# A change to a kernel

A Trainium2 kernel in raw Bass. Each change is traced through the code before it is run; then its result is given, and at the end why.

## The inputs

From the reference program:

~~~python
kernel_name = 'mk_gnn_resnorm_d2_gnn_r8_43d098'
~~~

The reference program's inputs, by name, type and shape:

~~~text
x: float32 [6250, 128]
src: int32 [100000]
dst: int32 [100000]
edge_attr_64: float32 [100000, 64]
edge_weight: float32 [100000]
L0_gnn_Wm: float32 [257, 128]
L0_gnn_bm: float32 [128]
L0_gnn_W1: float32 [256, 128]
L0_gnn_b1: float32 [128]
L0_gnn_W2: float32 [128, 128]
L0_gnn_b2: float32 [128]
L1_gnn_node_att_W: float32 [3, 128, 128]
L1_gnn_rel_att_W: float32 [3, 128, 128]
L1_gnn_rel_att_W1: float32 [3, 64, 128]
L1_gnn_rel_att_b1: float32 [3, 128]
L1_gnn_rel_att_W2: float32 [3, 128]
L1_gnn_rel_att_b2: float32 [3]
L1_gnn_node_fc_W: float32 [128, 128]
L1_gnn_node_fc_b: float32 [128]
L1_gnn_edge_fc_W: float32 [64, 64]
L1_gnn_edge_fc_b: float32 [64]
L1_gnn_out_fc_W: float32 [256, 128]
L1_gnn_out_fc_b: float32 [128]
L1_gnn_gate_W: float32 [128, 1]
L1_gnn_gate_b: float32 [1]
~~~

## The kernel

This version passes the check below. Parts that the changes do not touch are left out, as marked.

~~~python
from collections import namedtuple
from contextlib import ExitStack
import concourse.bass as bass
from concourse import mybir
F32 = mybir.dt.float32
I32 = mybir.dt.int32
BF16 = mybir.dt.bfloat16
F32R = mybir.dt.float32r
ALU = mybir.AluOpType
ACT = mybir.ActivationFunctionType
X = mybir.AxisListType.X
P = 128
# ... lines 13 to 15 left out
W = 32
JC = 8
JP = JC * P
# ... lines 19 to 28 left out
BIG = float(2.0 ** 100)
# ... lines 30 to 45 left out
    def add(self, ins):
        self.n += 1
        ins.then_inc(self.sem, 1)
        return self.n
    def wait(self, n=None):
# ... lines 51 to 70 left out
def tensors(nc, ctx):
# ... lines 72 to 75 left out
    t["ident"], t["shift"] = t["shift_ident"][:, 1:1 + P], t["shift_ident"][:, 0:P]
# ... lines 77 to 84 left out
    t["tile_of_job"] = sb("tile_of_job", [P, JC], I32)
# ... lines 86 to 92 left out
    t["banks"] = ctx.enter_context(nc.psum_tensor("banks", [P, 8, 512], F32))
# ... lines 94 to 97 left out
class Carve:
    def __init__(self, region):
        self.region, self.at = region, 0
    def __call__(self, cols, dt=F32, parts=P):
        words = cols if dt in (F32, I32) else -(-cols // 2)
        ap = self.region[0:parts, self.at:self.at + words]
# ... lines 104 to 106 left out
class RunsInput:
    def __init__(self, nc, ctx, new_sems, t):
# ... lines 109 to 112 left out
        self.ca = ca = region(nc, ctx, "b_region", 8190)
# ... lines 114 to 118 left out
        self.weT, self.w1, self.be = ca(2 * DE, parts=DE), ca(M * P, parts=DE), ca(1, parts=DE)
# ... lines 120 to 125 left out
        self.att, self.rel = ow(M * P), ow(M * P)
# ... lines 127 to 141 left out
    def load_out_weights(self, sp, i):
        for to, src in ((self.att.rearrange("p (m f) -> p m f", m=M), i["attT"].rearrange("m j d -> j m d")),
                        (self.rel.rearrange("p (m f) -> p m f", m=M), i["relT"].rearrange("m j d -> j m d")),
# ... lines 145 to 154 left out
def phase_tables(nc, new_sems, t, i, d, runs, block):
# ... lines 156 to 162 left out
    cb, ca = Carve(planes), Carve(planes)
# ... lines 164 to 176 left out
    tj = ca(JC)
    ws = ca(P)
    turned = [ca(G4) for _ in range(2)]
    bank = t["psum"]
    ident, ones = t["ident"], ca(P)
# ... lines 182 to 184 left out
    def _(pool):
# ... lines 186 to 190 left out
        c.add(nc.gpsimd.affine_select(out=ident[:, :], in_=ident[:, :], compare_op=ALU.not_equal, fill=1.0,
                                      base=0, pattern=[[-1, P]], channel_multiplier=1))
        c.add(nc.gpsimd.affine_select(out=upper, in_=ones, compare_op=ALU.is_gt, fill=0.0,
                                      base=0, pattern=[[1, P]], channel_multiplier=-1))
# ... lines 195 to 240 left out
    def starts_marked(dve, c):
        c.link(nc.vector.tensor_tensor(rec[:, :, ST:ST + P], dI, prevI, ALU.not_equal))
    def tiles_ends(dve, c):
        c.link(nc.vector.scalar_tensor_tensor(real, dd, float(PAD_DST), dd, ALU.is_lt, ALU.mult))
        c.link(nc.vector.reduce_max(km, real, X))
    def windows_counted(dve, c):
# ... lines 247 to 252 left out
        c.add(nc.vector.tensor_tensor_scan(kcum[:, 1:TC], ones[:, 0:TC - 1], km[:, 0:TC - 1], 0.0,
                                           ALU.mult, ALU.add))
# ... lines 255 to 273 left out
    def tiles_of_jobs(dve, c, k):
        c.link(nc.vector.tensor_scalar(cmp, srow, number[:, k:k + 1], 0.0, ALU.is_le, ALU.add,
                                       accum_out=tj[:, k:k + 1]))
        if k == JC - 1:
# ... lines 278 to 297 left out
    def start_rows(pe):
        pe.wait_ge(ch, CH_NIT)
        for k in range(TC):
            last = nc.tensor.matmul(bank[1 + k // 4][:, k % 4 * P:k % 4 * P + P],
                                    rec[:, k, START:START + 1].to_broadcast([P, P]), ident[:, :],
                                    start=True, stop=True)
        last.then_inc(peR, 1)
    def raw_turned(pe, g):
# ... lines 306 to 310 left out
        for j in range(GJ):
            last = nc.tensor.transpose(bank[4 + g % 2][:, j * P:(j + 1) * P], runs.rows[:, g, j, :], ident[:, :])
# ... lines 313 to 350 left out
CH_REC = CH_KM + 3 + 1
CH_NIT = CH_REC + 3
CH_ROWS = CH_NIT + 2
CH_TJ = CH_ROWS + JC + 1
def group_bases(nc, ring, eng_type, q, count=GJ):
    at = q % NG * GJ
    _, v = nc.values_load_multi_w_load_instructions(
        ring[0:1, at:at + count], engines=[eng_type], min_val=0, max_val=N,
        skip_runtime_bounds_check_because="the table's entries are held to at most N when it is made")
    return v
def iterations(eng, t):
    return eng.value_load(t["nit"][0:1, 0:1], min_val=MINIT, max_val=MAXIT)
def iterations_but_one(eng, t):
    return eng.value_load(t["nit"][0:1, 1:2], min_val=MINIT - 1, max_val=MAXIT - 1)
def gather_rows(nc, pool, t, table, idx, rows, idx_ready, rows_used, rows_turned, weights_turned, gathered, after_first,
                products_done, scored, spread):
    def gathers(q, part=range(GJ)):
        hold(pool)
        for j in part:
            s = q * GJ + j
            pool.indirect_dma_start(rows[:, s, :], None, table,
                                    bass.IndirectOffsetOnAxis(idx[:, s:s + 1], 0)).then_inc(gathered[q], 16)
    pool.wait_ge(idx_ready, NG)
    for q in range(NG):
        if q in PRODUCTS_BY:
            pool.wait_ge(products_done, PRODUCTS_BY[q])
        if q in TURNED_BY:
            pool.wait_ge(rows_turned, TURNED_BY[q] + NG)
        gathers(q)
        if q == 0:
            after_first()
    rest = iterations_but_one(pool, t)
    with pool.Fori(0, rest) as it:
        for q in range(NG):
            pool.wait_ge(rows_turned, it * NG + (NG + q - LAG + 1 + NG))
            pool.wait_ge(idx_ready, it * NG + (NG + q + 1))
            pool.wait_ge(rows_used, it * NG + (NG + q + 1))
            gathers(q, range(0, GJ // 2))
            pool.wait_ge(weights_turned, it * NG + (NG + q - LAGW + 1 + NG))
            gathers(q, range(GJ // 2, GJ))
    for q in range(TAIL):
        pool.wait_ge(idx_ready, rest * NG + (NG + q + 1))
        pool.wait_ge(rows_used, rest * NG + (NG + q + 1))
        gathers(q)
RG = 6
LAG = 3
PRODUCTS_BY = {2: 4, 3: 8, 4: 13}
TURNED_BY = {5: 1, 6: 2, 7: 3}
LAGW = 6
ST16 = 16
LASTST = 4
HB = 3
STEPS = 3
LEASH = 4
LOOKS_FROM = 12
NE = 8
NEC = -(-PG // NE)
UNITS = PG // 2
UC = NE // 2
assert PG == 2 * UNITS and NE == 2 * UC
MARK_AT, SEL_AT, COUNT_AT, STEP = 16, 14, 21, 2
SHIFT_AT, HAS_AT = 114, 119
PART_PE, PART_DVE, PART_STEP = 118, 122, 5
CHAIN_AT, PREFIX_AT, NUMBER_AT, START_AT, ROWS_AT, OUT_WEIGHTS_AT, TILES_AT = 3, 8, 9, 10, 11, 12, 12
NC4 = -(-NBLK // 4)
def widths(c):
# ... lines 417 to 423 stand in the diff
    return (t["acc"][:, 2:5, :].rearrange("p a b -> p (a b)")[:, JOB_AT:JOB_AT + JC * TW]
            .rearrange("p (a b) -> p a b", a=JC))
def phase_runs(nc, new_sems, t, i, d, runs, tables, jr, block):
    with ExitStack() as ctx:
        (pre, pre2, ch, ex, flg, hse, tm, ra, dt, gc, ohd, sel, cnt, has, fxi, fxd, enT, enc, enb,
         hr, hrc, gd, h1, h1c, h2, h2d, xbd, owp, owc, ows) = new_sems(*["b_" + n for n in (
                "fold_product", "fold_copied", "chain", "extra_chain", "flag_rows",
                "setup_done", "mlp_product", "relu_done", "dots_done", "gates_copied", "owner_marked",
                "owner_rows", "owner_counted", "counts_shifted", "fix_index", "fix_done",
                "end_turned", "end_scanned", "end_turned_back", "has_rows", "has_copied", "part_done", "hidden",
                "hidden_copied", "hidden_out", "hidden_out_taken", "x_biased", "out_product", "out_copied",
                "out_stored")])
        fg, fsc = new_sems.kept("b_fix_gathered", "b_fix_stored")
        job = jobs_of(t)
        ld, wld, xl, owl, gat = (runs.edges_loaded, runs.weights_loaded, runs.x_loaded, runs.out_weights_loaded, runs.gathered)
        hst = new_sems(*[f"b_runs_stored{s}" for s in range(HB)])
        eld = new_sems("b_even_features_loaded", "b_odd_features_loaded")
        gst = new_sems(*[f"b_gates_stored{s}" for s in range(2)])
        ca, cb, rows, H = runs.ca, runs.cb, runs.rows, runs.H
        other = Carve(t["gate_col"][:, :, :].rearrange("p a b -> p (a b)"))
        stepped = t["psum"][0][:, 0:STEPS * P].rearrange("p (s f) -> p s f", f=P)
        wwp = t["psum"][0][:, STEPS * P:(STEPS + 1) * P]
        rt = [[c(2 * G4) for _ in range(M)] for c in (cb, other)]
        wgt, rst, dF = runs.wgt, runs.rst, ca(EP + 1)
        dI = rst.bitcast(I32)
        ea = cb(2 * UC * G4).rearrange("p (s e) -> p s e", s=2 * UC)
        gout = [cb(G4) for _ in range(2)]
        wf, w2m = ca(M * P), ca(M * W)
        weT, w1, be, b1, w2, wwb, sideI = runs.weT, runs.w1, runs.be, runs.b1, runs.w2, runs.wwb, runs.sideI
        bf = ca(M)
        side = ca(4)
        mine = ca(NBLK), ca(NBLK)
        later = ca(P)
        oh = [ca(P) for _ in range(2)]
        scr = ca(EP)
        cp = ca(2 * NBLK).rearrange("p (a b) -> p a b", a=2)
        cross, pen, single, fix = ca(1), ca(1), ca(1), ca(1)
        fixI = ca(1, I32)
        penrow, crossrow = ca(P), ca(P)
        total, prev = ca(NBLK), ca(NBLK)
        ctot, inn, fixrows, fixed = ca(P), ca(P), ca(P), ca(P)
        wd, w1a, w1b, w2n, bm, hb1, b2r = runs.wd, runs.w1a, runs.w1b, runs.w2n, runs.bm, runs.hb1, runs.b2r
        nhb1 = ca(1)
        hrep, G = cb(G4), cb(G4)
        att, rel, o1, o2, wout = runs.att, runs.rel, runs.o1, runs.o2, runs.wout
        xT = t["hT"]
        negH1 = t["acc"][:, 0, :]
        xb = t["acc"][:, 1, 0:NP].rearrange("p (b f) -> p b f", f=P)
        bank, banks = t["psum"], t["banks"]
        ident = t["ident"]
        two = lambda k, a, z: banks[:, k:k + 2, a:z]
        halves = lambda ap: ap.rearrange("p (h e) -> p h e", h=2)
        LASTR = 2 * EP
        def all_stored(s):
            n = len(range(s, EP // ST16, HB))
            return 16 * (n + LASTST - 1 if (EP // ST16 - 1) % HB == s else n)
        def s_done(k):
            return 2 * k if k else 1
        def r_done(k):
            return 2 * k + 3 if k < EP - 1 else LASTR
        @block.gpsimd
        def _(pool):
            for g in range(RAW, PG):
                if g >= RG:
                    pool.wait_ge(ch, s_done(GJ * (g - RG) + GJ - 1))
                u = g // 2
                for j in range(GJ):
                    if u > LEASH and (g % 2, j) == (0, 0):
                        pool.wait_ge(dt, u - 3 if u >= LOOKS_FROM else u - LEASH)
                    if u >= LOOKS_FROM and (g % 2, j) == (0, 2):
                        pool.wait_ge(tm, M * u - 5)
                    if u >= LOOKS_FROM and (g % 2, j) == (1, 1):
                        pool.wait_ge(tm, M * u - 3)
                    if u >= LOOKS_FROM and (g % 2, j) == (1, 3):
                        pool.wait_ge(dt, u - 2)
                    runs.gather(pool, d["B"], g, j)
            pool.wait_ge(tables.ch, CH_TJ)
            pool.wait_ge(tables.stt, 16)
            pool.wait_ge(tm, M * UNITS)
            def gather_jobs(a, z):
                for k in range(a, z):
                    pool.indirect_dma_start(job[:, k, :], None, d["tiles"],
                                            bass.IndirectOffsetOnAxis(t["tile_of_job"][:, k:k + 1], 0)).then_inc(jr, 16)
            gather_jobs(0, EARLY_JOBS)
            pool.wait_ge(fxi, 1)
            for s in range(HB):
# ... lines 510 to 519 stand in the diff
            for b in range(EP // ST16):
                s = b % HB
                steps = ST16 if b < EP // ST16 - 1 else ST16 // LASTST
                for a in range(0, ST16, steps):
                    sp.wait_ge(ch, r_done(ST16 * b + a + steps - 1))
                    sp.dma_start(d["runs"][0:EC, :].rearrange("(p k) f -> p k f", p=P)
                                 [:, ST16 * b + a:ST16 * b + a + steps, :],
                                 H[:, s * ST16 + a:s * ST16 + a + steps, :]).then_inc(hst[s], 16)
                if b == 2:
                    tables.store_tiles(sp)
                if b == 3:
                    sp.wait_ge(owc, 1)
                    sp.dma_start(d["wout"], wout).then_inc(ows, 16)
                if b == X_AT:
                    sp.wait_ge(runs.tables_stored, 2 * 16)
                    sp.wait_ge(tables.stt, 16)
                    sp.wait_ge(tables.ch, CH_TJ)
                    sp.wait_ge(ows, 16)
                if X_AT <= b < X_AT + NC4:
                    c = b - X_AT
                    z, n = widths(c)
                    sp.dma_start(xb[:, 4 * c:4 * c + z, :].rearrange("p b f -> p (b f)"), i["xrow"][:, c * G4:c * G4 + n]
                                 ).then_inc(xl, 16)
            for s in range(HB):
                sp.wait_ge(hst[s], all_stored(s))
            sp.wait_ge(xl, X_LOADS * 16)
        @block.tensor
        def _(pe):
            tables.b_products(pe)
            pe.wait_ge(wld, 8 * 16)
            nc.tensor.matmul(bank[0][:, 0:M * P], weT, w1, start=True, stop=True)
            for m in range(M):
                last = nc.tensor.matmul(bank[1][:, m:m + 1], w1[:, m * P:(m + 1) * P], be, start=True, stop=True)
            last.then_inc(pre, 1)
            pe.wait_ge(flg, 1)
            nc.tensor.matmul(bank[2][:, 0:P], cross.to_broadcast([P, P]), ident[:, :], start=True, stop=True)
            nc.tensor.matmul(bank[2][:, P:2 * P], pen.to_broadcast([P, P]), ident[:, :], start=True, stop=True
                             ).then_inc(pre, 1)
            tables.raw_turned(pe, 0)
            for g in range(RAW):
                if g + 1 < RAW:
                    tables.raw_turned(pe, g + 1)
                tables.raw_products(pe, g)
            pe.wait_ge(runs.raw_ready, RAW)
            pe.wait_ge(pre2, 1)
            def out_weights():
                pe.wait_ge(owl, 4 * 16)
                pe.wait_ge(tables.ch, CH_ROWS)
                for k in range(M):
                    nc.tensor.matmul(bank[2][:, 0:P], att[:, k * P:(k + 1) * P], o1, start=(k == 0), stop=(k == M - 1))
                for m in range(M):
                    last = nc.tensor.matmul(bank[2][:, (1 + m) * P:(2 + m) * P], rel[:, m * P:(m + 1) * P], o2,
                                            start=True, stop=True)
                last.then_inc(owp, 1)
            def mlp(u):
                pe.wait_ge(eld[u // UC % 2], 16 * (u // UC // 2 + 1))
                for m in range(M):
                    n = M * u + m
                    if n >= 2:
                        pe.wait_ge(ra, n - 1)
                    for h in range(2):
                        last = nc.tensor.matmul(bank[4 + n % 2 * 2 + h][:, :],
                                                wf[h * DE:(h + 1) * DE, m * P:(m + 1) * P],
                                                ea[h * DE:(h + 1) * DE, u % (2 * UC), :], start=True, stop=True)
                    last.then_inc(tm, 1)
            def dots(u):
                pe.wait_ge(ra, 3 * (u + 1))
# ... lines 587 to 609 left out
            def shifted_counts():
# ... lines 611 to 613 left out
                nc.tensor.matmul(bank[1][0:1, 2 * NBLK:4 * NBLK], ident[:, P - 1:P], cp, start=True, stop=True
                                 ).then_inc(has, 1)
            def node_part(c):
# ... lines 617 to 623 left out
                for k in range(z):
                    nc.tensor.matmul(bank[2][:, k * P:(k + 1) * P],
                                     t["has_n"][:, 4 * c + k:4 * c + k + 1].to_broadcast([P, P]), ident[:, :],
# ... lines 627 to 660 left out
            nc.tensor.transpose(bank[0][:, 0:P], H[:, (EP - 1) % (HB * ST16), :], ident[:, :]).then_inc(enT, 1)
            pe.wait_ge(enc, 1)
            nc.tensor.transpose(bank[1][:, 0:P], inn, ident[:, :]).then_inc(enb, 1)
# ... lines 664 to 721 left out
        def _(dve):
# ... lines 723 to 733 left out
            c.add(nc.vector.tensor_tensor(rst[:, 1:EP], dF[:, 1:EP], dF[:, 0:EP - 1], ALU.not_equal))
            c.link(nc.vector.memset(rst[:, 0:1], 1.0))
            c.add(nc.vector.tensor_tensor(pen, cross, single, ALU.mult))
            c.add(nc.vector.tensor_scalar(scr, dF[:, 0:EP], dF[:, 0:1], 0.0, ALU.is_equal, ALU.add, accum_out=fix))
            c.link(nc.vector.tensor_scalar(rst, rst, -BIG, None, ALU.mult))
            nc.vector.scalar_tensor_tensor(fixI, t["iota_c"][:, 0:1], float(EP), fix, ALU.mult, ALU.add
# ... lines 740 to 749 left out
            c.add(nc.vector.tensor_scalar(nhb1, hb1, -1.0, None, ALU.mult))
            c.link(nc.vector.tensor_scalar(total, t["iota_c"][:, :], t["iota_c"][:, 0:1], None, ALU.subtract))
            c.link(nc.vector.memset(side[0:1, 0:1], -1.0))
            for n in range(2):
                c.add(nc.vector.tensor_scalar(mine[n], total, side[:, 2 * n:2 * n + 1], -1.0, ALU.subtract, ALU.mult))
            dve.wait_ge(pre, 2)
            c.add(nc.vector.tensor_scalar(crossrow, bank[2][:, 0:P], 1.0, BIG, ALU.subtract, ALU.mult))
            c.link(nc.vector.tensor_scalar(penrow, bank[2][:, P:2 * P], 1.0, BIG, ALU.subtract, ALU.mult))
            nc.vector.memset(scr[:, 0:1], 0.0).then_inc(pre2, 1)
            def extra(g):
# ... lines 760 to 779 left out
                if TILES_AT <= g < TILES_AT + JC:
# ... lines 781 to 790 left out
            def step(k):
# ... lines 792 to 795 left out
                    dve.wait_ge(gat[s], 64 * (k // (GJ * RG) + 1))
                nc.vector.scalar_tensor_tensor(stepped[:, k % STEPS, :], wwp, wgt[:, k:k + 1], rows[:, s, j, :],
                                               ALU.mult, ALU.add).then_inc(ch, 1)
            def run(k):
                if k % ST16 == 0 and k >= HB * ST16:
                    b = k // ST16
                    dve.wait_ge(hst[b % HB], 16 * (b // HB))
                dve.wait_ge(ch, 2 * k + 1)
                n = HB * ST16
                nc.vector.scalar_tensor_tensor(H[:, k % n, :], H[:, (k - 1) % n, :], rst[:, k:k + 1],
                                               stepped[:, k % STEPS, :], ALU.add, ALU.max).then_inc(ch, 1)
            def mark_owner(b):
                if b >= 2:
                    dve.wait_ge(sel, b - 1)
                c.link(nc.vector.tensor_scalar(later, t["iota_r"][:, :], mine[1][:, b:b + 1], None, ALU.is_lt))
                nc.vector.scalar_tensor_tensor(oh[b % 2], t["iota_r"][:, :], mine[0][:, b:b + 1], later,
                                               ALU.is_ge, ALU.mult).then_inc(ohd, 1)
            def count(b):
                dve.wait_ge(sel, b + 1)
                c.add(nc.vector.tensor_copy(cp[:, 0, b:b + 1], bank[2][:, EP // 2:EP // 2 + 1]))
                nc.vector.tensor_scalar(scr.rearrange("p (h e) -> p h e", h=2), two(1, 0, EP // 2),
                                        t["iota_c"][:, b:b + 1], 0.0, ALU.is_le, ALU.add,
                                        accum_out=cp[:, 1, b:b + 1]).then_inc(cnt, 1)
            def has_edges():
                dve.wait_ge(cnt, NBLK)
                dve.wait_ge(has, 1)
                c.link(nc.vector.scalar_tensor_tensor(total, cp[:, 0, :], float(EP), cp[:, 1, :], ALU.mult, ALU.add))
                turned = bank[1][:, 0:4 * NBLK].rearrange("p (n a b) -> p n a b", n=2, a=2)
                c.link(nc.vector.tensor_copy(cp, turned[:, 0, :, :]))
                c.link(nc.vector.tensor_tensor(cp[0:1, :, 1:NBLK], cp[0:1, :, 1:NBLK], turned[0:1, 1, :, 0:NBLK - 1],
                                               ALU.add))
                c.link(nc.vector.scalar_tensor_tensor(prev, cp[:, 0, :], float(EP), cp[:, 1, :], ALU.mult, ALU.add))
                c.link(nc.vector.tensor_tensor(t["has_n"][:, :], total, prev, ALU.is_gt))
                nc.vector.scalar_tensor_tensor(total, total, -float(1 + EC), t["has_n"][:, :], ALU.add, ALU.mult
                                               ).then_inc(has, 1)
                dve.wait_ge(has, 2)
                c.link(nc.vector.tensor_scalar(t["end_idx"][:, :], total, float(EC), None, ALU.add))
            def part_of_dst(k):
                z, n = widths(k)
                dve.wait_ge(hrc, k + 1)
                if k:
                    dve.wait_ge(h1, k)
                nc.vector.scalar_tensor_tensor(G[:, 0:n], bank[1][:, 0:n], bm, hrep[:, 0:n], ALU.add, ALU.mult
                                               ).then_inc(gd, 1)
            def bias_x(k):
                z, n = widths(k)
                dve.wait_ge(xl, X_LOADS * 16)
                v = xb[:, 4 * k:4 * k + z, :]
                nc.vector.tensor_tensor(v, v, b2r.unsqueeze(1).to_broadcast([P, z, P]), ALU.add).then_inc(xbd, 1)
            def less_hidden(k):
                z, n = widths(k)
                dve.wait_ge(h2, k + 1)
                dve.wait_ge(xbd, k + 1)
                v = xb[:, 4 * k:4 * k + z, :]
                nc.vector.tensor_tensor(v, v, blocks_view(bank[1], 0, z), ALU.subtract).then_inc(h2d, 1)
            step(0)
            for k in range(EP):
                if k + 1 < EP:
                    step(k + 1)
                run(k)
                if k % GJ == GJ - 1:
                    extra(k // GJ)
            dve.wait_ge(enT, 1)
            c.link(nc.vector.tensor_tensor_scan(ctot, penrow, bank[0][:, 0:P], -BIG, ALU.add, ALU.max))
            c.add(nc.vector.memset(inn[:, 0:1], -BIG))
            nc.vector.tensor_tensor(inn[:, 1:P], ctot[:, 0:P - 1], crossrow[:, 1:P], ALU.add).then_inc(enc, 1)
# ... lines 862 to 874 stand in the diff
    return bank[:, 0:(z - a) * P].rearrange("p (b f) -> p b f", f=P)
def phase_nodes0(nc, new_sems, t, i, d, jgs, jr):
    with ExitStack() as ctx:
        (wld, ert, erc, p1, mx, p2, va, ask, root, sh, ln, xt, xtc, hp, hpc, st, ch) = new_sems(*["n_" + n for n in (
# ... lines 879 to 885 stand in the diff
        ca = region(nc, ctx, "n_region", 8190)
        cb = Carve(t["acc"][:, 2:5, :].rearrange("p a b -> p (a b)"))
        w1b, w2 = (ca(P) for _ in range(2))
        fcg = ca(P + 1)
        eps = ca(1)
        fcbr = ca(P)
        cb(JC * M * P)
        jg = gates_by_job(t)
        ends = cb(NBLK * P).rearrange("p (b f) -> p b f", f=P)
        aggT, hid, hrow = ([ca(G4) for _ in range(2)] for _ in range(3))
        v3 = lambda ap: ap.rearrange("p (b f) -> p b f", f=P)
        v, x1 = ([v3(ca(G4)) for _ in range(2)] for _ in range(2))
        stats = [ca(4 * 6).rearrange("p (b s) -> p b s", b=4) for _ in range(2)]
        mv = [ca(4 * 2).rearrange("p (b s) -> p b s", b=4) for _ in range(2)]
# ... lines 900 to 906 stand in the diff
        xb = t["acc"][:, 1, 0:NP].rearrange("p (b f) -> p b f", f=P)
        x1T = t["hT"]
        bank, banks = t["psum"], t["banks"]
        OUT = [bank[3], bank[7]]
        H = banks[:, 5:7, 0:2 * (P + 1)].rearrange("p a (b f) -> p a b f", f=P + 1)
        ident = t["ident"]
        block = ctx.enter_context(nc.Block(no_gpsimd_drain=True))
        rows_of = lambda ap, c, z: ap[c * G4:c * G4 + z * P, :].rearrange("(b p) f -> p b f", p=P)
        @block.sync
        def _(sp):
            for dst, src in ((w1b, i["W1"][D:2 * D, :]), (w2, i["W2"]), (fcg[:, 0:P], i["fc"]), (fcg[:, P:P + 1], i["gw"]),
                             (fcbr, i["fcbv"].partition_broadcast(P))):
                sp.dma_start(dst, src).then_inc(wld, 16)
            sp.wait_ge(jb, JOBS_DONE)
# ... lines 921 to 929 stand in the diff
                sp.dma_start(rows_of(d["h"], c, z), v3(hrow[c % 2])[:, 0:z, :]).then_inc(hst[c % 2], 16)
            def store_x1(c):
                z, n = widths(c)
                sp.wait_ge(ln, c + 1)
                sp.dma_start(d["x1"][c, :, 0:n], x1[c % 2][:, 0:z, :].rearrange("p b f -> p (b f)")).then_inc(x1s[c % 2], 16)
            for c in range(NC4 + 1):
                if c:
                    store_h(c - 1)
                if c < NC4:
                    store_x1(c)
            sp.wait_ge(jst, (GJ + 2) * 16)
            for s in range(2):
                sp.wait_ge(x1s[s], 16 * len(range(s, NC4, 2)))
                sp.wait_ge(hst[s], 16 * len(range(s, NC4, 2)))
        @block.gpsimd
        def _(pool):
            for b in range(NBLK):
                pool.indirect_dma_start(ends[:, b, :], None, d["runs"],
                                        bass.IndirectOffsetOnAxis(t["end_idx"][:, b:b + 1], 0)).then_inc(gat[b // 4], 16)
            for k in range(JC):
                pool.indirect_dma_start(jg[:, k, :, :].rearrange("p m e -> p (m e)"), None, d["gates"][0:TC * P, :],
                                        bass.IndirectOffsetOnAxis(t["tile_of_job"][:, k:k + 1], 0)).then_inc(jgs, 16)
            new_sems.clear_ended()
        @block.tensor
        def _(pe):
            pe.wait_ge(jb, JOBS_BASE)
            nc.tensor.matmul(bank[4][0:JC, 0:P], base, ident[:, :], start=True, stop=True).then_inc(jt, 1)
            for b, field in ((5, job[:, :, SRC:SRC + P]), (3, rel)):
                if b == 3:
                    pe.wait_ge(jb, JOBS_DONE)
                for half in range(2):
                    for k in range(4):
# ... lines 962 to 967 stand in the diff
                pe.wait_ge(gat[c], 16 * z)
                if c >= 2:
                    pe.wait_ge(erc, c - 1)
                for k in range(z):
                    last = nc.tensor.transpose(bank[c % 2][:, k * P:(k + 1) * P], ends[:, 4 * c + k, :], ident[:, :])
                last.then_inc(ert, 1)
            def hidden(c):
                z, n = widths(c)
                pe.wait_ge(erc, c + 1)
                if c:
                    pe.wait_ge(mx, c)
                nc.tensor.matmul(bank[2][:, 0:n], w1b, aggT[c % 2][:, 0:n], start=True, stop=True).then_inc(p1, 1)
            def out(c):
                z, n = widths(c)
                pe.wait_ge(mx, c + 1)
                if c == 0:
                    pe.wait_ge(jrc, 2)
                if c >= 2:
                    pe.wait_ge(va, c - 1)
                for k in range(z):
                    last = nc.tensor.matmul(OUT[c % 2][:, k * P:(k + 1) * P], hid[c % 2][:, k * P:(k + 1) * P], w2,
                                            start=True, stop=True)
                last.then_inc(p2, 1)
            def turn_x1(c):
                z, n = widths(c)
# ... lines 993 to 998 stand in the diff
                    last = nc.tensor.transpose(bank[4][:, k * P:(k + 1) * P], x1[c % 2][:, k, :], ident[:, :])
                last.then_inc(xt, 1)
            def h_rows(c):
                z, n = widths(c)
                pe.wait_ge(xtc, c + 1)
                if c:
                    pe.wait_ge(hpc, c)
                for k in range(z):
                    last = nc.tensor.matmul(H[:, k // 2, k % 2, :], x1T[:, (4 * c + k) * P:(4 * c + k + 1) * P], fcg,
                                            start=True, stop=True)
                last.then_inc(hp, 1)
            for n in range(NC4 + 2):
                if n < NC4:
                    turn_rows(n)
                if 0 <= n - 2:
                    turn_x1(n - 2)
                if n < NC4:
                    hidden(n)
                if 0 <= n - 2:
                    h_rows(n - 2)
                if n < NC4:
                    out(n)
        @block.scalar
        def _(act):
            for half in range(2):
                act.wait_ge(jt, 4 + half)
                nc.scalar.activation(t["rel_col"][:, half * 512:half * 512 + 512], bank[(3, 7)[half]][:, :], ACT.Copy
                                     ).then_inc(jrc, 1)
            act.wait_ge(wld, 5 * 16)
            act.wait_ge(st, 1)
            def copy_rows(c):
                z, n = widths(c)
                act.wait_ge(ert, c + 1)
                if c >= 2:
                    act.wait_ge(p1, c - 1)
                nc.scalar.activation(aggT[c % 2][:, 0:n], bank[c % 2][:, 0:n], ACT.Copy).then_inc(erc, 1)
            def square_root(c):
                z, n = widths(c)
                act.wait_ge(ask, c + 1)
                nc.scalar.activation(std[c % 2][:, 0:z], mv[c % 2][:, 0:z, 1], ACT.Sqrt, bias=eps).then_inc(root, 1)
            def norm(c):
                z, n = widths(c)
                act.wait_ge(sh, c + 1)
                if c >= 2:
                    act.wait_ge(x1s[c % 2], 16 * (c // 2))
                    act.wait_ge(xt, c - 1)
                for k in range(z):
                    last = nc.scalar.activation(x1[c % 2][:, k, :], v[c % 2][:, k, :], ACT.Identity,
                                                bias=nmean[c % 2][:, k:k + 1], scale=std[c % 2][:, k:k + 1])
                last.then_inc(ln, 1)
            def copy_x1(c):
                z, n = widths(c)
                act.wait_ge(xt, c + 1)
                nc.scalar.activation(x1T[:, c * G4:c * G4 + n], bank[4][:, 0:n], ACT.Copy).then_inc(xtc, 1)
            for n in range(NC4 + 2):
                if n < NC4:
                    copy_rows(n)
                if 0 <= n - 2:
                    copy_x1(n - 2)
                if 0 <= n - 1 < NC4:
                    square_root(n - 1)
                    norm(n - 1)
        @block.vector
        def _(dve):
            c_ = Count(dve, ch)
            nc.vector.memset(eps, EPS).then_inc(st, 1)
            nc.vector.memset(t["hT"][:, NP:ACCW], 0.0).then_inc(st, 1)
            b_ = Count(dve, jb)
            dve.wait_ge(jr, 16 * JC)
            b_.link(nc.vector.tensor_tensor(tmp8, jnum, job[:, :, START], ALU.subtract))
            b_.link(nc.vector.scalar_tensor_tensor(base, tmp8, float(W), job[:, :, FIRST], ALU.mult, ALU.add))
            b_.link(nc.vector.tensor_scalar(base, base, float(N), None, ALU.min))
            assert b_.n == JOBS_BASE
            b_.link(nc.vector.tensor_tensor(rel, job[:, :, DST:DST + P],
# ... lines 1073 to 1086 stand in the diff
                dve.wait_ge(p1, c + 1)
                if c >= 2:
                    dve.wait_ge(p2, c - 1)
                nc.vector.tensor_tensor(hid[c % 2][:, 0:n], bank[2][:, 0:n], negH1[:, c * G4:c * G4 + n], ALU.max
                                        ).then_inc(mx, 1)
            def stats_of(c):
                z, n = widths(c)
                dve.wait_ge(p2, c + 1)
                if c >= 2:
                    dve.wait_ge(ln, c - 1)
                nc.vector.tensor_tensor(v[c % 2][:, 0:z, :], blocks_view(OUT[c % 2], 0, z), xb[:, 4 * c:4 * c + z, :],
                                        ALU.add).then_inc(va, 1)
                dve.wait_ge(va, c + 1)
                for k in range(z):
                    c_.add(nc.vector.bn_stats(stats[c % 2][:, k, :], v[c % 2][:, k, :]))
                c_.wait()
                for k in range(z):
                    last = nc.vector.bn_aggr(mv[c % 2][:, k, :], stats[c % 2][:, k, :])
                last.then_inc(ask, 1)
            def shift(c):
                z, n = widths(c)
                dve.wait_ge(root, c + 1)
                c_.link(nc.vector.reciprocal(std[c % 2][:, 0:z], std[c % 2][:, 0:z]))
                nc.vector.scalar_tensor_tensor(nmean[c % 2][:, 0:z], mv[c % 2][:, 0:z, 0], -1.0, std[c % 2][:, 0:z],
                                               ALU.mult, ALU.mult).then_inc(sh, 1)
            def copy_h_rows(c):
                z, n = widths(c)
                dve.wait_ge(hp, c + 1)
                if c >= 2:
                    dve.wait_ge(hst[c % 2], 16 * (c // 2))
                to = hrow[c % 2].rearrange("p (a b f) -> p a b f", a=2, f=P)
                gate = t["gate_n"][:, 4 * c:4 * c + z]
                if z == 4:
                    nc.vector.tensor_copy(gate.rearrange("p (a b) -> p a b", a=2), H[:, :, :, P])
                    last = nc.vector.tensor_tensor(to, H[:, :, :, 0:P],
                                                   fcbr.unsqueeze(1).unsqueeze(1).to_broadcast([P, 2, 2, P]), ALU.add)
                else:
                    nc.vector.tensor_copy(gate, H[:, 0, 0:z, P])
                    last = nc.vector.tensor_tensor(to[:, 0, 0:z, :], H[:, 0, 0:z, 0:P],
                                                   fcbr.unsqueeze(1).to_broadcast([P, z, P]), ALU.add)
                last.then_inc(hpc, 1)
            assert all(widths(c)[0] in (1, 2, 4) for c in range(NC4))
            for n in range(NC4 + 2):
                if 0 <= n - 1 < NC4:
                    stats_of(n - 1)
                if n < NC4:
                    bound_hidden(n)
                if 0 <= n - 1 < NC4:
                    shift(n - 1)
                if 0 <= n - 2:
                    copy_h_rows(n - 2)
JOBS_BASE = 3
JOBS_DONE = 8
def one_hot(nc, t, table, col, out):
    rel = table[:, bass.ds(col, GJ)].unsqueeze(2).to_broadcast([P, GJ, W])
    return nc.vector.tensor_tensor(out, t["iota_w"][:, :].unsqueeze(1).to_broadcast([P, GJ, W]), rel, ALU.is_equal)
def gates_by_job(t):
    return (t["acc"][:, 2:5, :].rearrange("p a b -> p (a b)")[:, 0:JC * M * P]
            .rearrange("p (c m e) -> p c m e", c=JC, m=M))
def phase_edges(nc, new_sems, t, i, d, jgs):
    with ExitStack() as ctx:
        (zero, idxr, gt, tp, hc, wn, sT, pn, mn, sl, lkp, vv, rf, ex, fa, pt, wt, bw, ohs, res, pwl, owl, rpd, hcp, hcc, gsd, ug, ad, sc, ch) = new_sems(
            *["d_" + n for n in (
                "zeroed", "idx_ready", "gates_turned", "rows_turned", "rows_copied", "windows_copied", "scores", "penalty", "lowest",
                "picks", "links_picked", "bounds_spread", "reference", "exp_done", "factor_done", "weights_turned",
                "weights_copied", "gate_weights", "one_hot", "rescaled", "fc_loaded", "out_weights_loaded", "carried_reference", "h_columns", "h_columns_copied", "gates_done", "sums", "windows_added", "scan_chain", "chain")])
# ... lines 1153 to 1156 left out
        ca = region(nc, ctx, "d_region", 9588)
# ... lines 1158 to 1177 left out
        bank, banks = t["psum"], t["banks"]
        TURNED, SCORES, WEIGHTS, BOUNDS = bank[0], bank[1], bank[2], bank[3]
        ident, pick = t["ident"], t["pick"]
# ... lines 1181 to 1210 left out
        def _(sp):
# ... lines 1212 to 1216 left out
            def load_rel(it, h):
                sp.wait_ge(rf, it * NG + (half * (h + 1) - NG + CREDIT))
                hold(sp)
                sp.dma_start(relr[:, half * h:half * (h + 1), :].rearrange("p s e -> p (s e)"),
                             d["rel"][:, bass.ds(it * (NG * P) + half * h * P, half * P)].unsqueeze(1)
# ... lines 1222 to 1247 left out
        def _(pe):
            jg = gates_by_job(t)
            pe.wait_ge(jgs, 16 * JC)
            for s, b in enumerate(GATE_BANKS):
                for k in range(4):
                    last = nc.tensor.transpose(bank[b][:, k * P:(k + 1) * P], jg[:, s % 2 * 4 + k, s // 2, :], ident[:, :])
# ... lines 1254 to 1263 left out
            def turn_rows(it, q):
# ... lines 1265 to 1267 left out
                for j in range(GJ):
                    last = nc.tensor.transpose(TURNED[:, j * P:(j + 1) * P], rows[:, s * GJ + j, :], ident[:, :])
# ... lines 1270 to 1284 left out
            def turn_weights(it, q):
                pe.wait_ge(ex, it * NG + (q + 1 + CREDIT))
                pe.wait_ge(wt, it * NG + (q - 1 + 1 + CREDIT))
                nc.tensor.transpose(WEIGHTS[:, 0:P], PT[q % 2], ident[:, :]).then_inc(pt, 1)
# ... lines 1289 to 1394 left out
        def _(dve):
# ... lines 1396 to 1398 left out
            c.link(nc.vector.memset(vals[1], BIG))
# ... lines 1400 to 1405 left out
            for s in range(2):
                c.add(nc.vector.scalar_tensor_tensor(sel[s][:, 0:8:2], wcol.to_broadcast([P, GJ]), 0.0, blk,
                                                     ALU.is_equal, ALU.mult))
                c.add(nc.vector.memset(sel[s][:, 8:9], 1.0))
            c.link(nc.vector.tensor_scalar(wneg, wcol, -ROOT, None, ALU.mult))
            nc.vector.memset(acc[:, 0:2, :], 0.0).then_inc(zero, 1)
            planes = acc[:, 2:5, :].rearrange("p a b -> p (a b)")
            nc.vector.memset(planes[:, JOB_AT:JOB_AT + JC * TW], 0.0).then_inc(zero, 1)
            dve.wait_ge(gt, 2 * M)
            nc.vector.memset(planes[:, 0:(JC * M + NBLK) * P], 0.0).then_inc(zero, 1)
            dve.wait_ge(zero, 3)
            dve.wait_ge(gsd, 2 * M + 1)
            def lowest(it, q):
# ... lines 1419 to 1424 left out
                nc.vector.tensor_tensor_reduce(low[q % 2], pen[q % 2], SCORES[:, 0:P], 1.0, BIG * 0.5,
                                               ALU.add, ALU.min, vals[q % 2][:, 8:9]).then_inc(mn, 1)
            def picks(it, q):
# ... lines 1428 to 1430 left out
                nc.vector.scalar_tensor_tensor(sel[q % 2][:, 1:9:2], relr[:, s, P - 1:P].to_broadcast([P, GJ]), wcol,
                                               blk, ALU.is_equal, ALU.mult).then_inc(sl, 1)
            def gate_weights(it, q):
# ... lines 1434 to 1438 left out
                nc.vector.tensor_tensor(
                    wts[q % 2][:, :, 1:4, :], oh.unsqueeze(2).to_broadcast([P, GJ, M, W]),
                    t["gate_col"][:, :, bass.ds(col, GJ)].rearrange("p m j -> p j m").unsqueeze(3)
                    .to_broadcast([P, GJ, M, W]), ALU.mult).then_inc(bw, 1)
            PER = 3
            def references(it, q):
# ... lines 1445 to 1450 left out
                cc.add(nc.vector.tensor_scalar(selpen[a], sel[a], -BIG, BIG, ALU.mult, ALU.add))
                cc.link(nc.vector.tensor_tensor_scan(fwd, lnk[a][:, 0:8], BOUNDS[:, 0:8], vals[b][:, 7:8],
                                                     ALU.add, ALU.min))
                cc.link(nc.vector.tensor_tensor_scan(vals[a][:, 0:8][:, ::-1], lnk[a][:, 1:9][:, ::-1],
                                                     fwd[:, ::-1], BIG, ALU.add, ALU.min))
                hold(dve)
                nc.vector.tensor_tensor_reduce(selpen[a], vals[a], selpen[a], 1.0, BIG * 0.5, ALU.add, ALU.min,
# ... lines 1458 to 1493 left out
def phase_nodes1(nc, new_sems, t, i, d, out):
    with ExitStack() as ctx:
# ... lines 1496 to 1501 left out
        ca = region(nc, ctx, "g_region", 7000)
# ... lines 1503 to 1515 left out
        bank = t["psum"]
        ident = t["ident"]
# ... lines 1518 to 1542 left out
        def _(pool):
            pool.wait_ge(cf, 1)
            for n in range(-2, NC4 - 1):
                if n + 1 >= 0:
# ... lines 1547 to 1549 left out
                    nc.gpsimd.tensor_tensor(x1[s][:, 0:z, :], x1[s][:, 0:z, :], col(cx, c, z), ALU.mult).then_inc(xm, 1)
# ... lines 1551 to 1563 left out
        def _(pe):
# ... lines 1565 to 1576 left out
            def turn_sums(to, a, z):
                for b in range(a, z):
                    last = nc.tensor.transpose(to[:, K * b:K * (b + 1)], acc[0:K, 4, b * P:(b + 1) * P], ident[0:K, 0:K])
# ... lines 1580 to 1640 left out
        def _(dve):
# ... lines 1642 to 1648 left out
            c_.link(nc.vector.tensor_tensor(cu, gate, t["has_n"][:, :], ALU.mult))
            c_.add(nc.vector.tensor_tensor(chh, gate, cu, ALU.subtract))
            c_.add(nc.vector.tensor_scalar(cx, gate, -1.0, 2.0, ALU.mult, ALU.add))
# ... lines 1652 to 1658 left out
            def join(c):
                z, n = widths(c)
                dve.wait_ge(bi, c + 1)
                for k in range(1, K):
                    to, before = sA[c % 2], done if k > 1 else None
                    done = []
                    for b in range(z):
                        if before:
                            h_.wait(before[b])
                        last = nc.vector.scalar_tensor_tensor(to[:, b, :], bank_of(c, b, k), rz[:, 4 * c + b, k:k + 1],
                                                              to[:, b, :], ALU.mult, ALU.add)
# ... lines 1670 to 1687 left out
            def shift(c):
# ... lines 1689 to 1691 left out
                nc.vector.scalar_tensor_tensor(nmean[c % 2][:, 0:z], mv[c % 2][:, 0:z, 0], -1.0, std[c % 2][:, 0:z],
                                               ALU.mult, ALU.mult).then_inc(sh, 1)
# ... lines 1694 to 1700 left out
def build(nc, i, out):
    def dram(name, shape, dt=F32):
        return nc.dram_tensor("d_" + name, shape, dt).ap()
    d = dict(tiles=dram("tiles", [TC * P, TW]), B=dram("src_product", [NP, P]),
# ... lines 1705 to 1707 left out
             x1=dram("x1", [NC4, P, G4]), h=dram("h", [NP, P]), rel=dram("rel", [GJ, JP * P // GJ]), link=dram("link", [2 * JP], BF16))
    new_sems = Semaphores(nc)
# ... lines 1710 to 1757 left out
~~~

## The check

Each version is built for the chip and then run in the instruction-level simulator with its race detector on. The run must end, and the outputs must be finite and agree with the reference within bounds. A version can fail by a data race, a semaphore race, a deadlock, NaN or inf, wrong values, a read of memory that it has not written, or a refusal by the build. The simulator fills memory that was never written with NaN and refuses most reads of bytes that still belong to an earlier tile.

## Change 1, to the kernel above

~~~diff
--- before.py
+++ after.py
@@ -417,7 +417,7 @@
     z = min(4, NBLK - 4 * c)
     return z, z * P
 JOB_AT = 12288
-EARLY_JOBS = 5
+EARLY_JOBS = 6
 X_AT = 5
 X_LOADS = 6 + NC4
 def jobs_of(t):
@@ -510,10 +510,11 @@
                 pool.wait_ge(hst[s], all_stored(s))
             pool.indirect_dma_start(fixrows, None, d["runs"],
                                     bass.IndirectOffsetOnAxis(fixI[:, 0:1], 0)).then_inc(fg, 16)
-            gather_jobs(EARLY_JOBS, JC)
+            gather_jobs(EARLY_JOBS, JC - 1)
             pool.wait_ge(fxd, 1)
             pool.indirect_dma_start(d["runs"], bass.IndirectOffsetOnAxis(fixI[:, 0:1], 0), fixed, None
                                     ).then_inc(fsc, 16)
+            gather_jobs(JC - 1, JC)
             pool.wait_ge(fsc, 16)
         @block.sync
         def _(sp):
@@ -862,13 +863,13 @@
             planes = t["acc"][:, 2:5, :].rearrange("p a b -> p (a b)")
             dve.wait_ge(dt, UNITS)
             nc.vector.memset(planes[:, (JC * M + NBLK) * P:JOB_AT], 0.0)
-            dve.wait_ge(fg, 16)
-            dve.wait_ge(enb, 1)
-            nc.vector.tensor_tensor(fixed, fixrows, bank[1][:, 0:P], ALU.max).then_inc(fxd, 1)
             dve.wait_ge(tm, M * UNITS)
             for s in range(2):
                 dve.wait_ge(gst[s], 32 * (UNITS // 2))
             nc.vector.memset(planes[:, JOB_AT + JC * TW:3 * ACCW], 0.0)
+            dve.wait_ge(fg, 16)
+            dve.wait_ge(enb, 1)
+            nc.vector.tensor_tensor(fixed, fixrows, bank[1][:, 0:P], ALU.max).then_inc(fxd, 1)
 def hold(eng):
     eng.nop(nofuse=True)
 def blocks_view(bank, a, z):
@@ -879,7 +880,8 @@
                 "weights_loaded", "rows_turned", "rows_copied", "hidden_product", "hidden_bounded", "out_product",
                 "x_added", "root_asked", "root_done", "shift_done", "normed", "x1_turned", "x1_copied", "h_rows",
                 "h_rows_copied", "eps", "chain")])
-        jb, jt, jcp, jrc, jst = new_sems("n_jobs", "n_jobs_turned", "n_jobs_copied", "n_rel_copied", "n_jobs_stored")
+        jb, jt, jcp, jrc, jst, jlk = new_sems("n_jobs", "n_jobs_turned", "n_jobs_copied", "n_rel_copied", "n_jobs_stored",
+                                              "n_links_copied")
         x1s = new_sems("n_x1_even_stored", "n_x1_odd_stored")
         hst = new_sems("n_h_even_stored", "n_h_odd_stored")
         gat = new_sems.kept(*[f"n_rows_gathered{c}" for c in range(NC4)])
@@ -900,7 +902,8 @@
         std, nmean = ([ca(4) for _ in range(2)] for _ in range(2))
         job, jnum = jobs_of(t), t["iota_c"][:, 0:JC]
         rel = ca(JP).rearrange("p (a b) -> p a b", a=JC)
-        linked, linkt = ca(JC), ca(2 * JC, BF16).rearrange("p (a b) -> p a b", a=JC)
+        linked, marks = ca(JC), ca(2 * JC).rearrange("p (e c) -> p e c", e=2)
+        linkt = ca(2 * P, BF16, parts=JC)
         base, tmp8 = ca(JC), ca(JC)
         baseI = ca(P, I32, parts=JC)
         negH1 = t["acc"][:, 0, :]
@@ -921,9 +924,10 @@
             for j in range(GJ):
                 sp.dma_start(d["rel"][j, :].rearrange("(c q e) -> q c e", c=JC, e=P), rel[j:P:GJ, :, :]
                              ).then_inc(jst, 16)
-            sp.dma_start(d["link"].rearrange("(c p e) -> p c e", p=P, e=2), linkt).then_inc(jst, 16)
             sp.wait_ge(jcp, 1)
             sp.dma_start(d["base"].rearrange("(c p) -> c p", p=P), baseI).then_inc(jst, 16)
+            sp.wait_ge(jlk, 1)
+            sp.dma_start(d["link"].rearrange("(c n) -> c n", c=JC), linkt).then_inc(jst, 16)
             def store_h(c):
                 z, n = widths(c)
                 sp.wait_ge(hpc, c + 1)
@@ -962,6 +966,10 @@
                         last = nc.tensor.matmul(bank[(b, b + 1 if b == 5 else 7)[half]][:, k * P:(k + 1) * P],
                                                 field[:, half * 4 + k, :], ident[:, :], start=True, stop=True)
                     last.then_inc(jt, 1)
+            for e in range(2):
+                last = nc.tensor.matmul(bank[4][0:JC, (1 + e) * P:(2 + e) * P], marks[:, e, :], ident[:, :],
+                                        start=True, stop=True)
+            last.then_inc(jt, 1)
             pe.wait_ge(wld, 5 * 16)
             def turn_rows(c):
                 z, n = widths(c)
@@ -993,6 +1001,7 @@
                 pe.wait_ge(ln, c + 1)
                 if c == 0:
                     pe.wait_ge(jcp, 3)
+                    pe.wait_ge(jlk, 1)
                 if c:
                     pe.wait_ge(xtc, c)
                 for k in range(z):
@@ -1073,14 +1082,18 @@
                                             base.unsqueeze(2).to_broadcast([P, JC, P]), ALU.subtract))
             b_.link(nc.vector.tensor_tensor(linked, jnum, job[:, :, START], ALU.is_equal))
             b_.link(nc.vector.scalar_tensor_tensor(linked, job[:, :, ST], 1.0, linked, ALU.subtract, ALU.mult))
-            b_.add(nc.vector.tensor_scalar(linkt[:, :, 0], linked, 1.0, BIG, ALU.add, ALU.mult))
-            b_.add(nc.vector.tensor_scalar(linkt[:, :, 1], rel[:, :, P - 1], 0.0, BIG, ALU.not_equal, ALU.mult))
+            b_.add(nc.vector.tensor_single_scalar(marks[:, 0, :], linked, 1.0, ALU.add))
+            b_.add(nc.vector.tensor_single_scalar(marks[:, 1, :], rel[:, :, P - 1], 0.0, ALU.not_equal))
             assert b_.n == JOBS_DONE
             dve.wait_ge(jt, 1)
             nc.vector.tensor_copy(baseI, bank[4][0:JC, 0:P]).then_inc(jcp, 1)
             for half in range(2):
                 dve.wait_ge(jt, 2 + half)
                 nc.vector.tensor_copy(t["src_col"][:, half * 512:half * 512 + 512], bank[5 + half][:, :]).then_inc(jcp, 1)
+            dve.wait_ge(jt, 6)
+            nc.vector.tensor_scalar(linkt.rearrange("c (p e) -> c p e", e=2),
+                                    bank[4][0:JC, P:3 * P].rearrange("c (e p) -> c p e", e=2), BIG, None, ALU.mult
+                                    ).then_inc(jlk, 1)
             dve.wait_ge(wld, 5 * 16)
             def bound_hidden(c):
                 z, n = widths(c)
~~~

### Trace

1. Hunks in order.
- `EARLY_JOBS` 5 to 6: job slot 5 is gathered in the early batch; `job`, `jr`.
- Pool of `phase_runs`: gathers 6..6 before `fxd`, gather 7 after the scatter of `fixed`; `jr`, `fsc`.
- DVE of `phase_runs`: the `fixed` op with its waits `fg`, `enb` moves behind the last memset; `fxd`, `bank[1]`.
- New semaphore `jlk`.
- `marks` fp32 [128, 2, 8]; `linkt` becomes bf16 [8, 256].
- SP: the `link` store moves behind `jlk`; `jst`, `d["link"]`.
- PE: two matmuls into `bank[4][0:8, 128:384]`, sixth increment of `jt`.
- `turn_x1(0)` also waits for `jlk`.
- DVE: writes `marks`, then reads `bank[4]` into `linkt`.

2. Slot 5 gathered earlier: does it land on bytes still in use? `job` starts at plane word 12288, and slot k covers 12288 + k·TW onward. `cb` carves the same planes: `rt[0]` 3×1024, `ea` 2·UC·G4 = 8×512 = 4096, `gout` 2×512, `hrep` and `G` 512 each, with M = 3 and G4 = 512 as `dots` and `bank[..][:, :]` imply. The sum is 9216 words, below 12288. `rows` and `H` belong to `runs`, and their carve lines are left out, as is TW. The early batch waits for `tables.ch >= CH_TJ`, `tables.stt >= 16` and `tm >= M * UNITS`. The late batch also sits behind `hst[s] >= all_stored(s)`, which covers the stores of `H`. Slot 5 loses that wait, so it would race if `H` lay under slot 5. The printed lines do not place `H`, so they show no overlap. This point stays open.

3. Gather counts. `gather_jobs(0, 6)`, `gather_jobs(6, 7)` and `gather_jobs(7, 8)` give 8 gathers, and `jr` reaches 128 = `16 * JC`, the value in `dve.wait_ge(jr, 16 * JC)`. Gather 7 keeps every earlier wait because it is issued later still. It reads `d["tiles"]` and writes slot 7, while the scatter beside it reads `fixed` and writes `d["runs"]`: disjoint bytes. The pool no longer has anything after gather 7 except `wait_ge(fsc, 16)`. Its reader is guarded by `jr`, which is passed into the next phase, and the only wait is on the full 128.

4. The moved `fixed` op: can `fxd` now sit in a cycle? It follows `tm >= M * UNITS` and `gst[s] >= 32 * (UNITS // 2)`. `tm` comes from `mlp` on PE, which the pool itself awaits before its fix gather. `gst` counts gate stores, whose issuing lines are left out. They hold the MLP results, and no printed wait on `fxd` exists outside the pool. Is the memset from `JOB_AT + JC * TW` still ordered? It loses the waits on `fg` and `enb`. `fg` guards `fixrows` and `enb` guards `bank[1]`, neither in the planes. `fg` also implied `hst` complete, since the pool waits `all_stored(s)` first. That matters only if `H` lies past the job area, the same unprinted placement as in step 2. The memset keeps `dt`, `tm`, `gst` and the end of the DVE chain.

5. `marks` written. `Count` totals: links 1–3 (`JOBS_BASE`), `rel` 4, `linked` 5 and 6, the two adds 7 and 8 = `JOBS_DONE`. `marks[:, 0, :]` reads `linked` after link 6, and `marks[:, 1, :]` reads `rel` after link 4. PE executes `pe.wait_ge(jb, JOBS_DONE)` at `b == 3`, ahead of the new matmuls, so both halves are complete. The DVE ops have one SBUF input and an immediate. The name `tensor_single_scalar` appears nowhere else in the printed code, and the Trainium skill does not say anything about it; the form is an ordinary one-scalar op.

6. New matmuls. lhsT `marks[:, e, :]` is [128, 8] fp32 and rhs `ident` is [128, 128], so the output is [8, 128], at columns 128:256 and 256:384 of bank 4. Each has `start=True`, which clears bits only, so `base` in columns 0:128 keeps its data. `jt` runs 1 (base), 2 and 3 (banks 5, 6), 4 and 5 (banks 3, 7), 6 (marks). The ACT waits on 4 and 5 are unchanged. The Trainium skill, "PSUM — Partial Sum Buffer", says matmuls complete in program order, so `jt >= 6` covers both.

7. Bank 4 has a second user at that time. DVE runs `dve.wait_ge(jt, 1)` then `tensor_copy(baseI, bank[4][0:JC, 0:P]).then_inc(jcp, 1)`. This reads bank 4, partitions 0–7, quadrant 0. The marks matmuls write bank 4, partitions 0–7, quadrant 0, at other columns. Is the write ordered after the read? PE's waits before them are `jb >= 3` and `jb >= 8`. Both increments come from DVE instructions issued before the `baseI` copy, so they say nothing about that copy. The first PE wait on `jcp` is `pe.wait_ge(jcp, 3)` in `turn_x1(0)`, much later. In the other direction the copy waits only for `jt >= 1`, not 6. The printed PE lines ahead of the new matmuls hold no other wait.

8. By hand: DVE finishes op 8 and `jb` = 8. `jt` is already 1 or more, so DVE starts the `baseI` copy. The same event releases PE into 8 matmuls on banks 3 and 7, then the 2 on bank 4. Only timing separates the copy from the write. The same PSUM page states that a PE write and a VectorE read on one bank and quadrant collide even at disjoint columns, and that guarding must be per bank and quadrant, not per address. In the old code the next PE write to bank 4 stood behind `jcp >= 3`. The new write has no such guard, so the pair is unordered.

9. The `linkt` read waits `jt >= 6`, and the next PE write to bank 4 waits `jlk >= 1` in `turn_x1(0)`. DVE reaches `jlk` needing only `jt` 6, which PE gives before `turn_rows`, so there is no cycle. One PSUM input and a bf16 SBUF output are legal.

10. Layout and values. `linkt[c, 2p + e]` = BIG·marks[p, e, c] is stored at c·256 + 2p + e, equal to the old `(c p e)`. `linked + 1` and the compare pass through the identity and are scaled by 2^100, exact in bf16. `jst` still counts GJ + 2 = 6 stores. SP waits `jlk >= 1` before reading `linkt`. Region growth is 16 + 128 − 8 = 136 words, small.

11. Weighing. Counts, layout and deadlock checks close. Steps 2 and 4 rest on an unprinted placement and show no fault. Steps 7 and 8 show a missing order on every schedule: the marks matmuls write bank 4, quadrant 0, with no semaphore path to or from the `baseI` copy. The forecast is that the race detector reports a PSUM bank conflict there. A pass would need a detector that compares only addresses.

Verdict before the run: it fails with a data race (chance of passing: 27 in 100).

### Result

The version failed with a data race.

~~~text
PsumBankConflict: PSUM bank conflict (core 0): PE WRITE(banks) and the earlier DVE READ(banks) both use PSUM bank 4, partitions 0-31, and nothing orders them: the earlier instruction is DVE instruction #1884 and engine PE is only synchronized with DVE instructions through #1883.
Prior Instruction I-10982 : DVE TensorCopy wait:S[n_jobs_turned]>=1 out=[dt.int32@n_region_set+6906:[[8190, 8], [1, 128]]] in=[dt.float32@banks_set+2048:[[4096, 8], [1, 128]]]  update:S[n_jobs_copied]++1
Current Instruction I-10443 :  PE Matmult out=[dt.float32@banks_set+2176:[[4096, 8], [1, 128]]] in=[dt.float32@shift_ident_set+1:[[129, 128], [1, 128]], dt.float32@n_region_set+6746:[[8190, 128], [1, 8]]] start_tensor_calc=True stop_tensor_calc=True tile_size=(128, 32) tile_position=(0, 0) 
Prior Instruction Traceback:
  File
~~~

## Trying a fix

Steps 7 and 8 found it: DVE #1884 is the `baseI` copy reading bank 4, and the PE `Matmult` is a `marks` product. PE knows DVE only through #1883. A wait for the copy's own increment, `jcp >= 1`, must precede those products.

~~~diff
--- before.py
+++ after.py
@@ -967,4 +967,5 @@
                                                 field[:, half * 4 + k, :], ident[:, :], start=True, stop=True)
                     last.then_inc(jt, 1)
+            pe.wait_ge(jcp, 1)
             for e in range(2):
                 last = nc.tensor.matmul(bank[4][0:JC, (1 + e) * P:(2 + e) * P], marks[:, e, :], ident[:, :],
~~~

The first increment of `jcp` comes from the `baseI` copy, so both products now follow its read of bank 4. That copy needs only `jt >= 1`, given earlier by PE, so no cycle arises. Later `jcp` increments follow the counted one on DVE. `jt >= 6` and `jlk` order the next read and write. The remaining risk is a later fault hidden so far, in the `link` layout or values, or at a left-out reader. Chance of passing: 88 in 100.

The patched version passed the check.

The run confirms the order: no conflict on bank 4 is reported and the outputs agree in the simulator; the patched version was not run on a chip. The patch cures the fault and keeps the change whole. The printed code shows no second place to mend. The early gather and the moved `fixed` op passed only together with the rest.

## Why change 1 failed

The rule comes from the Trainium skill, "PSUM — Partial Sum Buffer": two engines on one bank and quadrant must be ordered by a semaphore, even at disjoint columns. Before the change the next PE write to bank 4 came in `turn_x1(0)`, behind `pe.wait_ge(jcp, 3)`.

A run on a chip would be harmed if the two overlapped in time: the page reports `PSUM_COLLISION` and mostly wrong data for the reader.

The trace in hindsight. Steps 7 and 8 decided it. The recount holds: 9216 words, `jr` 128, `jb` 8, `jt` 6, 136 words.

Step 2's comparison of that sum with 12288 is unsupported: it takes `runs.cb` to start at word 0 of the planes, and the lines that make `runs.cb` and carve from it first are left out. The waits on `tm` and `gst` ahead of the memset past the job area suggest that `ea` and `gout` reach beyond word 12288, so slot 5 is more likely kept safe by the pool's wait on `tm` than by disjoint words.

Steps 2 and 4 rested on the left-out placement of `H`, and step 4 also on the left-out gate stores; step 5 guessed that `tensor_single_scalar` builds. Step 4's "That matters only if `H` lies past the job area" is too strong: `fg` also stood behind `pool.wait_ge(tables.stt, 16)`, and the lines that show what `tables.stt` guards are left out. The patched version keeps all of these lines, so the build doubt is settled and the others are settled for the simulator only. The message of the failing run also settles step 11's doubt: for this PE write and DVE read in PSUM the detector compares banks and quadrants, not addresses.

To carry over. When a change puts a new matmul output into free columns of a PSUM bank already in use, list every VectorE or ScalarE access to that bank and quadrant. Find for each a chain of semaphore waits that starts at the completion of one of the two, or of an instruction known to complete after it, and that holds back the other; disjoint columns do not protect them.
